# A change to a kernel

A Trainium2 kernel in Tile for eight cores. Each change is traced through the code before it is run; then its result is given, and at the end why.

## The inputs

From the reference program:

~~~python
kernel_name = 'mk_xattn_seq_d2_seqx_r4_a4f9e6'
~~~

The reference program's inputs, by name, type and shape, before any split over the cores:

~~~text
x: bfloat16 [2, 1024, 256]
ctx_1024: bfloat16 [2, 77, 256]
L0_xattn_Wq: bfloat16 [256, 256]
L0_xattn_bq: bfloat16 [256]
L0_xattn_Wk: bfloat16 [256, 256]
L0_xattn_bk: bfloat16 [256]
L0_xattn_Wv: bfloat16 [256, 256]
L0_xattn_bv: bfloat16 [256]
L1_xattn_sa_in_w: bfloat16 [768, 256]
L1_xattn_sa_in_b: bfloat16 [768]
L1_xattn_sa_out_w: bfloat16 [256, 256]
L1_xattn_sa_out_b: bfloat16 [256]
L1_xattn_ln1_g: bfloat16 [256]
L1_xattn_ln1_b: bfloat16 [256]
L1_xattn_cq_w: bfloat16 [256, 256]
L1_xattn_cq_b: bfloat16 [256]
L1_xattn_ck_w: bfloat16 [256, 256]
L1_xattn_ck_b: bfloat16 [256]
L1_xattn_cv_w: bfloat16 [256, 256]
L1_xattn_cv_b: bfloat16 [256]
L1_xattn_co_w: bfloat16 [256, 256]
L1_xattn_co_b: bfloat16 [256]
L1_xattn_ln2_g: bfloat16 [256]
L1_xattn_ln2_b: bfloat16 [256]
L1_xattn_w1: bfloat16 [1024, 256]
L1_xattn_b1: bfloat16 [1024]
L1_xattn_w2: bfloat16 [256, 1024]
L1_xattn_b2: bfloat16 [256]
L1_xattn_ln3_g: bfloat16 [256]
L1_xattn_ln3_b: bfloat16 [256]
~~~

## The kernel

This version passes the check below.

~~~python
import functools
from concourse import mybir, bass
from concourse.masks import make_identity
from concourse.libnrt import (
    TRN2_NUM_CORES_PER_NODE,
    PhysicalAddress,
    get_dma_mask_from_physical,
    logical_to_physical_core_id,
)
from concourse.kernels.custom_comms.operand import DstId, remote_transfer
F32 = mybir.dt.float32
BF = mybir.dt.bfloat16
I32 = mybir.dt.int32
AF = mybir.ActivationFunctionType
ALU = mybir.AluOpType
AX = mybir.AxisListType
EN = mybir.EngineType
NODE = TRN2_NUM_CORES_PER_NODE
KC = 77
EPS = 1e-5
BIG = 1e30
def input_shard_spec():
    return {
        "x": ("core_a", ("core_b", "hbm"), None),
        "ctx_1024": ("core_a", None, None),
    }
@functools.cache
def exchange_plan(node_id_4):
    phys_of = [logical_to_physical_core_id(lg, node_id_4, trn_type="TRN2") for lg in range(NODE)]
    progs = {}
    for lg, ps in enumerate(phys_of):
        chip = lg - lg % 8
        rank = lg % 8
        taken, writes = 0, []
        for x in (1, 2, 3):
            pd = phys_of[chip + (rank ^ x)]
            free = get_dma_mask_from_physical(ps, pd) & ~taken
            mine = [e for e in range(16) if free >> e & 1][:5]
            assert len(mine) == 5
            engines = sum(1 << e for e in mine)
            taken |= engines
            writes.append((x - 1, pd, engines))
        progs[ps] = writes
    return progs
def kernel(tc, ins, outs):
    nc = tc.nc
    with (
        tc.sbuf_pool(name="cst", bufs=1) as cst,
        tc.sbuf_pool(name="pp", bufs=4) as pp,
        tc.sbuf_pool(name="sm", bufs=2) as sm,
        tc.psum_pool(name="psS", bufs=2) as psS,
        tc.psum_pool(name="psO", bufs=2) as psO,
        tc.psum_pool(name="psM", bufs=2) as psM,
    ):
        xrk = cst.tile([128, 2, 3, 256], BF, name="xrk")
        xrv = cst.tile([128, 2, 3, 272], BF, name="xrv")
        every = cst.tile([128, 2, 8, 256], BF, name="every")
        with tc.collective(replica_groups=[list(range(8))], shared_outs=[xrk[:], xrv[:], every[:]], sems=6) as cc:
            body(tc, nc, ins, outs, cst, pp, sm, psS, psO, psM, xrk, xrv, every, cc)
def body(tc, nc, ins, outs, cst, pp, sm, psS, psO, psM, xrk, xrv, every, cc):
    L0 = lambda n: ins["L0_xattn_" + n]
    L1 = lambda n: ins["L1_xattn_" + n]
    mtile = lambda shape, dt, nm: psM.tile(shape, dt, name=nm, tag="M")
    s2tile = lambda shape, dt, nm: psS.tile(shape, dt, name=nm, tag="S")
    omk = lambda shape, dt, nm: psO.tile(shape, dt, name=nm, tag="O")
    otile = lambda: psO.tile([128, 16, 17], F32, name="O", tag="O")
    U32 = mybir.dt.uint32
    row1 = lambda ap: ap.rearrange("(o n) -> o n", o=1)
    two = lambda ap: ap.rearrange("(a b) -> a b", b=128)
    sab = L1("sa_in_b")
    x_sb = cst.tile([128, 2, 256], BF, name="x_sb")
    wq_n = cst.tile([128, 2, 256], BF, name="wq_n")
    ctx_sb = cst.tile([KC, 256], BF, name="ctx_sb")
    wk_n = cst.tile([128, 2, 256], BF, name="wk_n")
    wv = cst.tile([128, 2, 256], BF, name="wv")
    vA_ = cst.tile([4, 128], BF, name="vecsA")
    vL_ = cst.tile([8, 128], BF, name="vecsL")
    vB_ = cst.tile([14, 128], BF, name="vecsB")
    bvB = cst.tile([KC, 256], BF, name="bvB")
    nc.sync.dma_start(out=x_sb[:], in_=ins["x"][0].rearrange("(t p) d -> p t d", p=128))
    nc.scalar.dma_start(out=wq_n[:], in_=L0("Wq").rearrange("(c p) o -> p c o", p=128))
    nc.sync.dma_start(out=vA_[0:2, :], in_=two(L0("bq")))
    nc.sync.dma_start(out=vA_[2:4, :], in_=two(L0("bk")))
    nc.scalar.dma_start(out=ctx_sb[:], in_=ins["ctx_1024"][0])
    nc.sync.dma_start(out=wk_n[:], in_=L0("Wk").rearrange("(c p) o -> p c o", p=128))
    nc.sync.dma_start(out=wv[:], in_=L0("Wv").rearrange("(c p) o -> p c o", p=128))
    def load_nat(name, a, d, eng):
        t = cst.tile([128, a, d], BF, name=name + "_n")
        eng.dma_start(out=t[:], in_=L1(name).rearrange("(a p) d -> p a d", p=128))
        return t
    sa_n = load_nat("sa_in_w", 6, 256, nc.sync)
    ck_n = load_nat("ck_w", 2, 256, nc.sync)
    so_n = load_nat("sa_out_w", 2, 256, nc.sync)
    cq_n = load_nat("cq_w", 2, 256, nc.sync)
    cv_n = load_nat("cv_w", 2, 256, nc.sync)
    co_n = load_nat("co_w", 2, 256, nc.sync)
    w1_n = load_nat("w1", 8, 256, nc.sync)
    w2_n = load_nat("w2", 2, 1024, nc.sync)
    b1r = cst.tile([4, 2, 128], BF, name="b1r")
    for i, ap in enumerate((L1("cq_b"), L1("ck_b"), sab[512:768], L1("ln2_g"), L1("ln2_b"), L1("ln3_g"), L1("ln3_b"))):
        nc.sync.dma_start(out=vB_[2 * i:2 * i + 2, :], in_=two(ap))
    biasB = cst.tile([128, 4, 256], BF, name="biasB")
    for r, n in enumerate(("sa_out_b", "cv_b", "co_b", "b2")):
        nc.sync.dma_start(out=biasB[:, r, :], in_=row1(L1(n)).to_broadcast([128, 256]))
    nc.sync.dma_start(out=b1r[:], in_=L1("b1").rearrange("(f k m) -> k f m", f=2, k=4))
    sel4 = cst.tile([4, 4, 128], BF, name="sel4")
    zf = cst.tile([128, 512], BF, name="zf")
    nc.vector.memset(zf[:].bitcast(U32), 0)
    dum = cst.tile([1, 1], F32, name="dum")
    nc.vector.memset(dum[:], 0.0)
    ident = cst.tile([128, 128], BF, name="ident")
    make_identity(nc, ident[:])
    nident = cst.tile([128, 128], BF, name="nident")
    wqM = cst.tile([128, 2, 2, 2, 128], BF, name="wqM")
    saT = cst.tile([128, 2, 768], BF, name="saT")
    cqT = cst.tile([128, 2, 256], BF, name="cqT")
    nc.vector.memset(wqM[:].bitcast(U32), 0)
    ones_c = cst.tile([128, 1], BF, name="ones_c")
    nc.vector.memset(ones_c[:], 1.0)
    vA0 = cst.tile([KC, 16, 17], BF, name="vA0")
    nc.vector.memset(vA0[:, :, 16:17], 1.0)
    kvk = [cst.tile([128, 256], BF, name=f"kvk{t}") for t in range(2)]
    kvv = [cst.tile([128, 272], BF, name=f"kvv{t}") for t in range(2)]
    kT_v = lambda ap: ap.rearrange("p (h n) -> p h n", h=2)
    vA_v = lambda ap: ap.rearrange("p (h e) -> p h e", e=17)
    for t in range(2):
        nc.vector.memset(vA_v(kvv[t][:])[:, :, 16:17], 1.0)
    vA1 = cst.tile([KC, 16, 17], BF, name="vA1")
    nc.vector.memset(vA1[:, :, 16:17], 1.0)
    neghalf = cst.tile([128, 1], F32, name="neghalf")
    ebase = cst.tile([128, 1], F32, name="ebase")
    nc.vector.memset(neghalf[:], -0.5)
    nc.vector.memset(ebase[:], 1.2840254166877414)
    nc.gpsimd.dma_start(out=bvB[:], in_=row1(L0("bv")).to_broadcast([KC, 256]))
    nc.gpsimd.dma_start(out=vL_[4:6, :], in_=two(L1("ln1_g")))
    nc.gpsimd.dma_start(out=vL_[6:8, :], in_=two(L1("ln1_b")))
    nc.gpsimd.dma_start(out=vL_[0:4, :], in_=two(sab[0:512]))
    unpad = lambda ap: ap.rearrange("p (h e) -> p h e", e=16)
    par = lambda ap, e: ap.rearrange("p a (j e d) -> p a j e d", e=2, d=16)[:, :, :, e, :]
    with tc.manual_schedule(engines={EN.PE, EN.Activation, EN.DVE}):
        def fill(mk, n, w=512):
            f = mk([128, 512], F32, "fill")
            for _ in range(n):
                nc.tensor.matmul(f[:, 0:w], lhsT=zf[:, 0:128], rhs=zf[:, 0:w], start=True, stop=True)
        fill(mtile, 4)
        fill(mtile, 1, 256)
        nc.scalar.activation(dum[:], dum[:], AF.Exp)
        mE = cst.tile([128, 2], F32, name="mE")
        m8 = cst.tile([128, 8], F32, name="m8")
        nc.vector.reduce_sum(mE[:], ident[:].rearrange("p (j e d) -> p e j d", e=2, d=16), axis=AX.XY)
        xT = cst.tile([128, 2, 2, 128], BF, name="xT")
        px = mtile([128, 2, 2, 128], BF, "px")
        for t in range(2):
            for c in range(2):
                nc.tensor.transpose(px[:, t, c, :], x_sb[:, t, c * 128:(c + 1) * 128], ident[:])
        nc.vector.tensor_copy(xT[:], px[:])
        for e in range(2):
            (nc.vector.tensor_copy if e else nc.scalar.copy)(
                par(wqM[:, :, :, e, :].rearrange("p c h n -> p (c h) n"), e),
                par(wq_n[:].rearrange("p c (h n) -> p (c h) n", h=2), e))
        fill(mtile, 1)
        pvec = omk([128, 4], BF, "pvec")
        nc.tensor.transpose(pvec[:], vA_[:], ident[0:4, 0:4])
        colA = cst.tile([128, 2, 2], F32, name="colA")
        nc.vector.tensor_copy(colA[:].rearrange("p a b -> p (a b)"), pvec[:])
        colQ = cst.tile([128, 2, 2], F32, name="colQ")
        nc.vector.tensor_tensor(out=colQ[:], in0=colA[:, 0].unsqueeze(2).to_broadcast([128, 2, 2]),
                                in1=mE[:].unsqueeze(1).to_broadcast([128, 2, 2]), op=ALU.mult)
        def qproj(ps, t, hf):
            for e in range(2):
                for c in range(2):
                    nc.tensor.matmul(ps[:, e, :], lhsT=wqM[:, c, hf, e, :], rhs=xT[:, t, c, :], start=(c == 0), stop=(c == 1))
        def addcol(out, ps, cols, act):
            n = out.shape[1]
            if act:
                for g in range(n):
                    nc.scalar.activation(out[:, g, :], ps[:, g, :], AF.Identity, bias=cols[:, g:g + 1])
            else:
                nc.vector.tensor_tensor(out=out, in0=ps, in1=cols.unsqueeze(2).to_broadcast([128, n, out.shape[2]]), op=ALU.add)
        qT0 = [cst.tile([128, 2, 2, 128], BF, name=f"qT0_{t}") for t in range(2)]
        kT0 = cst.tile([128, 2, KC], BF, name="kT0")
        pqs = [[mk([128, 2, 128], F32, "pq") for mk in (s2tile, omk)] for t in range(2)]
        ctxT = cst.tile([128, 2, KC], BF, name="ctxT")
        qproj(pqs[0][0], 0, 0)
        addcol(qT0[0][:, 0], pqs[0][0][:], colQ[:, 0], False)
        pc = mtile([128, 2, 128], BF, "pc")
        for c in range(2):
            nc.tensor.transpose(pc[:, c, 0:KC], ctx_sb[:, c * 128:(c + 1) * 128], ident[0:KC, 0:KC])
        nc.scalar.copy(ctxT[:], pc[:, :, 0:KC])
        qproj(pqs[0][1], 0, 1)
        addcol(qT0[0][:, 1], pqs[0][1][:], colQ[:, 1], True)
        pk = mtile([128, 2, KC], F32, "pk")
        for hf in range(2):
            for c in range(2):
                nc.tensor.matmul(pk[:, hf, :], lhsT=wk_n[:, c, hf * 128:(hf + 1) * 128], rhs=ctxT[:, c, :], start=(c == 0), stop=(c == 1))
        addcol(kT0[:], pk[:], colA[:, 1], False)
        for hf in range(2):
            qproj(pqs[1][hf], 1, hf)
        def scores(S, np_, kT, q, jp):
            for hf in range(2):
                for b in range(2):
                    c0 = b * 512 + hf * 256
                    r = slice(64 * jp + 32 * b, 64 * jp + 32 * b + 32)
                    nc.tensor.matmul(S[0:np_, c0:c0 + 256], lhsT=kT[r, hf, :],
                                     rhs=q[r, hf, :, :].rearrange("p e n -> p (e n)"),
                                     start=True, stop=True, tile_position=(64 * jp + 32 * b, 0))
        def pvmm(O, Pm, np_, vA, jp, start, last):
            for hf in range(2):
                for b in range(2):
                    for e in range(2):
                        h = 8 * hf + 4 * jp + 2 * b + e
                        c0 = b * 512 + hf * 256 + e * 128
                        nc.tensor.matmul(O[:, h, :], lhsT=Pm[0:np_, c0:c0 + 128], rhs=vA[:, h, :],
                                         start=start, stop=start or (last and hf + b + e == 3))
        def expu(S, np_):
            Pm = pp.tile([128, 1024], BF, name="Pm")
            nc.scalar.activation(Pm[0:np_, :], S[0:np_, :], AF.Exp, scale=0.25)
            return Pm
        def step(gen, n=1):
            for _ in range(n):
                if next(gen, "end") == "end":
                    return False
            return True
        ckT = cst.tile([128, 2, 256], BF, name="ckT")
        cvT = cst.tile([128, 2, 256], BF, name="cvT")
        soT = cst.tile([128, 2, 256], BF, name="soT")
        coT = cst.tile([128, 2, 256], BF, name="coT")
        w1T = cst.tile([128, 2, 1024], BF, name="w1T")
        w2T = cst.tile([128, 8, 256], BF, name="w2T")
        colL = cst.tile([128, 8], F32, name="colL")
        bd = cst.tile([128, 2, 8, KC], BF, name="bd")
        colB = cst.tile([128, 14], F32, name="colB")
        colBb = cst.tile([128, 14], BF, name="colBb")
        kT1 = cst.tile([128, 2, KC], BF, name="kT1")
        cbB = biasB[:, 2:4, :]
        x1 = cst.tile([128, 2, 256], F32, name="x1")
        def evac(out, in_, act):
            (nc.scalar.copy if act else nc.vector.tensor_copy)(out, in_)
        def prep_sa():
            for c in range(2):
                pt = mtile([128, 6, 128], BF, "pt")
                for o in range(6):
                    nc.tensor.transpose(pt[:, o, :], sa_n[:, o, c * 128:(c + 1) * 128], ident[:])
                evac(saT[:, c, :], pt[:].rearrange("p a n -> p (a n)"), True)
                yield
            pvl = s2tile([128, 8], BF, "pvl")
            nc.tensor.transpose(pvl[:], vL_[:], ident[0:8, 0:8])
            nc.vector.tensor_copy(colL[:], pvl[:])
            yield
        def wT(nat, na, nd, out, act, mk=mtile):
            k = max(1, 4 // na)
            for c0 in range(0, nd, k):
                kk = min(k, nd - c0)
                pt = mk([128, kk, na, 128], BF, "pt")
                for c in range(kk):
                    for o in range(na):
                        nc.tensor.transpose(pt[:, c, o, :], nat[:, o, (c0 + c) * 128:(c0 + c + 1) * 128], ident[:])
                evac(out[:, c0:c0 + kk, :], pt[:].rearrange("p c a n -> p c (a n)"), act)
                yield
        def prep_a():
            pvb = mtile([128, 14], BF, "pvecB")
            nc.tensor.transpose(pvb[:], vB_[:], ident[0:14, 0:14])
            nc.vector.tensor_copy(colB[:], pvb[:])
            nc.vector.tensor_copy(colBb[:], pvb[:])
            yield
            pk1 = mtile([128, 2, KC], F32, "pk1")
            for hf in range(2):
                for c in range(2):
                    nc.tensor.matmul(pk1[:, hf, :], lhsT=ckT[:, c, hf * 128:(hf + 1) * 128], rhs=ctxT[:, c, :], start=(c == 0), stop=(c == 1))
            nc.vector.tensor_tensor(out=kT1[:], in0=pk1[:], in1=colB[:, 2:4].unsqueeze(2).to_broadcast([128, 2, KC]), op=ALU.add)
            for hf in range(2):
                nc.gpsimd.tensor_tensor(out=bd[:, hf], in0=kT1[:, hf, :].unsqueeze(1).to_broadcast([128, 8, KC]),
                                        in1=m8[:].unsqueeze(2).to_broadcast([128, 8, KC]), op=ALU.mult)
            yield
            pb = mtile([128, 256], F32, "prso")
            for c in range(2):
                nc.tensor.matmul(pb[:], lhsT=colBb[:, 4 + c:5 + c].to_broadcast([128, 128]), rhs=soT[:, c, :], start=(c == 0), stop=(c == 1))
            rsoB = cst.tile([128, 256], F32, name="rsoB")
            nc.vector.tensor_tensor(out=rsoB[:], in0=pb[:], in1=biasB[:, 0, :], op=ALU.add)
            for t in range(2):
                nc.gpsimd.tensor_tensor(out=x1[:, t, :], in0=x1[:, t, :], in1=rsoB[:], op=ALU.add)
            yield
        def prep_b():
            pv1 = mtile([KC, 256], F32, "pv1")
            for c in range(2):
                nc.tensor.matmul(pv1[:], lhsT=ctxT[:, c, :], rhs=cvT[:, c, :], start=(c == 0), stop=(c == 1))
            nc.vector.tensor_tensor(out=vA1[:, :, 0:16], in0=unpad(pv1[:]), in1=unpad(biasB[0:KC, 1, :]), op=ALU.add)
            yield
        def prep_w():
            for c in range(2):
                for o0 in range(0, 8, 4):
                    pt = mtile([128, 4, 128], BF, "pt")
                    for o in range(4):
                        nc.tensor.transpose(pt[:, o, :], w1_n[:, o0 + o, c * 128:(c + 1) * 128], ident[:])
                    nc.vector.tensor_copy(w1T[:, c, o0 * 128:(o0 + 4) * 128], pt[:].rearrange("p a n -> p (a n)"))
                    yield
            yield from wT(w2_n, 2, 8, w2T, False)
        def prep_all():
            yield from wT(co_n, 2, 2, coT, False)
            yield from prep_a()
            yield from prep_b()
            yield from prep_w()
        prep = prep_all()
        O0 = [otile() for t in range(2)]
        LU = [(t, jp) for t in range(2) for jp in range(2)]
        Ss, Ps = {}, {}
        psa = prep_sa()
        def l0_S(i):
            t, jp = LU[i]
            Ss[i] = s2tile([128, 1024], F32, "S")
            scores(Ss[i], KC, kT0, qT0[t], jp)
        def l0_PV(i):
            t, jp = LU[i]
            pvmm(O0[t], Ps[i], KC, vA0, jp, True, False)
        l0_S(0)
        l0_S(1)
        Ps[0] = expu(Ss[0], KC)
        Ps[1] = expu(Ss[1], KC)
        for hf in range(2):
            addcol(qT0[1][:, hf], pqs[1][hf][:], colQ[:, hf], False)
        pv = mtile([KC, 256], F32, "pv")
        for c in range(2):
            nc.tensor.matmul(pv[:], lhsT=ctxT[:, c, :], rhs=wv[:, c, :], start=(c == 0), stop=(c == 1))
        nc.vector.tensor_tensor(out=vA0[:, :, 0:16], in0=unpad(pv[:]), in1=unpad(bvB[:]), op=ALU.add)
        nc.vector.reduce_sum(m8[:], ident[:].rearrange("p (j d) -> p j d", j=8), axis=AX.X)
        nc.vector.tensor_copy(sel4[:], ident[0:4, 0:4].unsqueeze(2).to_broadcast([4, 4, 128]))
        nc.vector.tensor_scalar(nident[:], ident[:], -1.0, None, op0=ALU.mult)
        l0_S(2)
        Ps[2] = expu(Ss[2], KC)
        l0_PV(0)
        l0_PV(1)
        l0_S(3)
        Ps[3] = expu(Ss[3], KC)
        step(psa, 2)
        l0_PV(2)
        step(wT(ck_n, 2, 2, ckT, True))
        same = exchange_plan(0) == exchange_plan(1)
        def recip(O, out):
            nc.vector.reciprocal(out, O[:, :, 16])
        def normalize(O, rc, out_ap):
            nc.vector.tensor_tensor(out=out_ap, in0=O[:, :, 0:16],
                                    in1=rc.unsqueeze(2).to_broadcast([128, 16, 16]), op=ALU.mult)
        def flag_a(sums):
            mx = sm.tile([128, 1], F32, name="mx")
            nc.vector.tensor_reduce(mx[:], sums, axis=AX.X, op=ALU.max)
            ind = sm.tile([128, 1], BF, name="ind")
            nc.vector.tensor_scalar(ind[:], mx[:], BIG, None, op0=ALU.is_gt)
            return ind
        def flag_b(ind, nm, mk=mtile):
            pf = mk([1, 1], F32, "pf")
            nc.tensor.matmul(pf[:], lhsT=ind[:], rhs=ones_c[:], start=True, stop=True)
            fl = cst.tile([1, 1], I32, name="fl_" + nm)
            nc.vector.tensor_copy(fl[:], pf[:])
            return fl
        def flag(sums, nm):
            return flag_b(flag_a(sums), nm)
        def load_flag(fl):
            return nc.values_load(fl[:], engines=[EN.PE, EN.DVE, EN.Pool, EN.SP, EN.Activation])
        def slow_attention(qsel, kTl, vAl, att):
            nk = len(kTl)
            kk = kTl[0].shape[2]
            halves = [range(k0, min(k0 + 4, nk)) for k0 in range(0, nk, 4)]
            for hf in range(2):
                with tc.For_i(0, 8, 1) as i8:
                    qs = sm.tile([128, 128], BF, name="sl_q")
                    qsel(qs, hf, i8)
                    Sl = []
                    m = sm.tile([128, 2], F32, name="sl_m")
                    for i, ks in enumerate(halves):
                        S = mtile([128, len(ks), kk], F32, "Sslow")
                        Sl.append(S)
                        for k in ks:
                            nc.tensor.matmul(S[:, k - ks[0], :], lhsT=qs[:], rhs=kTl[k][:, hf, :], start=True, stop=True)
                        nc.vector.tensor_reduce(m[:, i:i + 1], S[:], axis=AX.XY, op=ALU.max)
                    if len(halves) == 2:
                        nc.vector.tensor_tensor(out=m[:, 0:1], in0=m[:, 0:1], in1=m[:, 1:2], op=ALU.max)
                    d = sm.tile([128, nk, kk], F32, name="sl_d", tag="sl_d")
                    for i, ks in enumerate(halves):
                        nc.vector.tensor_scalar(d[:, ks[0]:ks[-1] + 1], Sl[i][:], m[:, 0:1], None, op0=ALU.subtract)
                    df = d[:].rearrange("p a b -> p (a b)")
                    Pq = sm.tile([128, nk, kk], BF, name="sl_p", tag="sl_p")
                    nc.gpsimd.tensor_tensor(out=Pq[:].rearrange("p a b -> p (a b)"), in0=ebase[:].to_broadcast([128, nk * kk]), in1=df, op=ALU.pow)
                    pt = mtile([128, nk, 128], BF, "sl_t")
                    for k in range(nk):
                        nc.tensor.transpose(pt[0:kk, k, :], Pq[:, k, :], ident[:])
                    PT = sm.tile([128, nk, 128], BF, name="sl_pt", tag="sl_pt")
                    nc.vector.tensor_copy(PT[0:kk], pt[0:kk])
                    po = mtile([128, 17], F32, "sl_o")
                    head = lambda ap: ap[:, bass.ds(8 * hf + i8, 1), :].rearrange("p f d -> p (f d)")
                    for k in range(nk):
                        nc.tensor.matmul(po[:], lhsT=PT[0:kk, k, :], rhs=head(vAl[k]), start=(k == 0), stop=(k == nk - 1))
                    rc = sm.tile([128, 1], F32, name="sl_rc")
                    nc.vector.reciprocal(rc[:], po[:, 16:17])
                    nc.vector.tensor_scalar(head(att[:]), po[:, 0:16], rc[:], None, op0=ALU.mult)
        def ln_bn(xin):
            st = sm.tile([128, 6], F32, name="st")
            nc.vector.bn_stats(st[:], xin)
            return st
        def ln_stats(xin):
            return ln_fin(ln_bn(xin))
        def ln_fin(st, ag=None, rs=None):
            if ag is None:
                ag = sm.tile([128, 2], F32, name="ag")
                rs = sm.tile([128, 1], F32, name="rs")
            nc.vector.bn_aggr(ag[:], st[:])
            ve = sm.tile([128, 1], F32, name="ve")
            nc.vector.tensor_scalar(ve[:], ag[:, 1:2], EPS, None, op0=ALU.add)
            nc.gpsimd.tensor_tensor(out=rs[:], in0=ve[:], in1=neghalf[:], op=ALU.pow)
            return ag, rs
        def ln_apply(xin, ag, rs):
            xh = sm.tile([128, 256], BF, name="xh")
            for c in range(2):
                cs = slice(c * 128, c * 128 + 128)
                nc.vector.tensor_scalar(xh[:, cs], xin[:, cs], ag[:, 0:1], rs[:], op0=ALU.subtract, op1=ALU.mult)
            return xh
        def ln_transpose(mk, xh, gcol, bcol, outT, act_half, act_all=False):
            pts = [mk([128, 128], BF, "ptl") for c in range(2)] if act_half else [mk([128, 2, 128], BF, "ptl")]
            for c in range(2):
                nc.tensor.transpose(pts[c][:] if act_half else pts[0][:, c, :], xh[:, c * 128:(c + 1) * 128], ident[:])
            for c in range(2):
                src = pts[c][:] if act_half else pts[0][:, c, :]
                if act_all or (c == 0 and act_half):
                    nc.scalar.activation(outT[:, c, :], src, AF.Identity, bias=bcol[:, c:c + 1], scale=gcol[:, c:c + 1])
                else:
                    nc.vector.tensor_scalar(outT[:, c, :], src, gcol[:, c:c + 1], bcol[:, c:c + 1], op0=ALU.mult, op1=ALU.add)
        xn1 = [cst.tile([128, 2, 128], BF, name=f"xn1_{t}") for t in range(2)]
        qb = [cst.tile([128, 2, 128], BF, name=f"qb_{t}") for t in range(2)]
        qM = [cst.tile([128, 2, 8, 128], BF, name=f"qM_{t}") for t in range(2)]
        rcs = cst.tile([128, 2, 2, 16], F32, name="rcs0")
        atts = [cst.tile([128, 16, 16], F32, name=f"att0_{t}") for t in range(2)]
        def l0_lt(t, xh, mk):
            for c in range(2):
                pt = mk([128, 128], BF, "ptl")
                nc.tensor.transpose(pt[:], xh[:, c * 128:(c + 1) * 128], ident[:])
                if c == 0 and t == 0:
                    nc.scalar.activation(xn1[t][:, c, :], pt[:], AF.Identity, bias=colL[:, 6 + c:7 + c], scale=colL[:, 4 + c:5 + c])
                else:
                    nc.vector.tensor_scalar(xn1[t][:, c, :], pt[:], colL[:, 4 + c:5 + c], colL[:, 6 + c:7 + c], op0=ALU.mult, op1=ALU.add)
        def add_x1(t):
            nc.vector.tensor_tensor(out=x1[:, t, :], in0=atts[t][:].rearrange("p h d -> p (h d)"), in1=x_sb[:, t, :], op=ALU.add)
        def l0_ind(t):
            nc.vector.tensor_copy(rcs[:, t, 1], O0[t][:, :, 16])
            return flag_a(rcs[:, t].rearrange("p a h -> p (a h)"))
        def l0_if(t, fl, ag, rs):
            rv = load_flag(fl)
            with tc.If(rv > 0):
                qa = sm.tile([128, 2, 128], BF, name="sl_qa")
                nc.vector.tensor_tensor(out=qa[:], in0=qT0[t][:, :, 0, :], in1=qT0[t][:, :, 1, :], op=ALU.add)
                slow_attention(lambda qs, hf, i8: nc.vector.tensor_scalar(qs[:], qa[:, hf, :], m8[:, bass.ds(i8, 1)], None, op0=ALU.mult),
                               [kT0[:]], [vA0[:]], atts[t])
                add_x1(t)
                ln_fin(ln_bn(x1[:, t, :]), ag, rs)
        recip(O0[0], rcs[:, 0, 0])
        normalize(O0[0], rcs[:, 0, 0], atts[0][:])
        ind0 = l0_ind(0)
        add_x1(0)
        st0 = ln_bn(x1[:, 0, :])
        l0_PV(3)
        fl0 = flag_b(ind0, "l0a", s2tile)
        ln0 = ln_fin(st0)
        step(psa)
        l0_if(0, fl0, *ln0)
        xh0 = ln_apply(x1[:, 0, :], *ln0)
        recip(O0[1], rcs[:, 1, 0])
        l0_lt(0, xh0, s2tile)
        normalize(O0[1], rcs[:, 1, 0], atts[1][:])
        ind1 = l0_ind(1)
        add_x1(1)
        st1 = ln_bn(x1[:, 1, :])
        def send(t, src, dst, sem):
            for arm in tc.SwitchCoreId([EN.Pool], n=NODE if same else 4 * NODE):
                trs = []
                for slot, pd, eng in exchange_plan(arm.node_id_4 & 1)[arm.pa.phys]:
                    pa = PhysicalAddress.from_phys(pd)
                    trs.append(remote_transfer(
                        dst_ids=[DstId(rid=pa.rid, pnc=pa.pnc)], dma_engine_mask=eng, remote_sem=sem.sem,
                        src=src[:], dst=dst[:, t, slot, :]))
                cc.remote_dma_fused(trs)
            cc.wait_inc(sem, 15, acquire=[dst[:, t]])
        class QKV:
            def __init__(self, t):
                self.t = t
                self.src = lambda c: xn1[t][:, c, :]
            def k(self):
                self.psk = mtile([128, 2, 128], F32, "pk")
                for hf in range(2):
                    for c in range(2):
                        nc.tensor.matmul(self.psk[:, hf, :], lhsT=saT[:, c, 256 + hf * 128:256 + (hf + 1) * 128], rhs=self.src(c), start=(c == 0), stop=(c == 1))
                addcol(kT_v(kvk[self.t][:]), self.psk[:], colL[:, 2:4], self.t == 0)
                send(self.t, kvk[self.t], xrk, cc.sems[self.t])
            def q(self):
                t = self.t
                psq = (mtile if t else s2tile)([128, 2, 128], F32, "pq")
                for hf in range(2):
                    for c in range(2):
                        nc.tensor.matmul(psq[:, hf, :], lhsT=saT[:, c, hf * 128:(hf + 1) * 128], rhs=self.src(c), start=(c == 0), stop=(c == 1))
                addcol(qb[t][:], psq[:], colL[:, 0:2], False)
            def qx(self, hf, nv):
                t = self.t
                for i in range(8):
                    if i < nv:
                        nc.vector.tensor_scalar(qM[t][:, hf, i, :], qb[t][:, hf, :], m8[:, i:i + 1], None, op0=ALU.mult)
                    else:
                        nc.scalar.mul(qM[t][:, hf, i, :], qb[t][:, hf, :], m8[:, i:i + 1])
            def v(self):
                psv = mtile([128, 256], F32, "pv")
                for c in range(2):
                    nc.tensor.matmul(psv[:], lhsT=self.src(c), rhs=saT[:, c, 512:768], start=(c == 0), stop=(c == 1))
                evac(vA_v(kvv[self.t][:])[:, :, 0:16], unpad(psv[:]), False)
            def send_v(self):
                send(self.t, kvv[self.t], xrv, cc.sems[2 + self.t])
        O1 = [None, None]
        def zero_O(t):
            O1[t] = otile()
            nc.tensor.matmul(O1[t][:].rearrange("p h d -> p (h d)"), lhsT=zf[:, 0:128], rhs=zf[:, 0:272], start=True, stop=False)
        p0 = QKV(0)
        p0.k()
        ln1 = ln_fin(st1)
        p0.v()
        p0.q()
        fl1 = flag_b(ind1, "l0b", s2tile)
        p0.qx(0, 5)
        l0_if(1, fl1, *ln1)
        p0.send_v()
        xh1 = ln_apply(x1[:, 1, :], *ln1)
        step(wT(cv_n, 2, 2, cvT, False))
        step(wT(so_n, 2, 2, soT, False))
        step(wT(cq_n, 2, 2, cqT, True, omk))
        kTs = [kT_v(kvk[t][:]) for t in range(2)] + [kT_v(xrk[:, t, s, :]) for t in range(2) for s in range(3)]
        vAs = [vA_v(kvv[t][:]) for t in range(2)] + [vA_v(xrv[:, t, s, :]) for t in range(2) for s in range(3)]
        x2 = cst.tile([128, 2, 256], F32, name="x2")
        x3 = cst.tile([128, 2, 256], F32, name="x3")
        x2b = cst.tile([128, 2, 256], F32, name="x2b")
        x3b = cst.tile([128, 2, 256], F32, name="x3b")
        xn2 = [cst.tile([128, 2, 128], BF, name=f"xn2_{t}") for t in range(2)]
        q2 = [cst.tile([128, 2, 128], BF, name=f"q2_{t}") for t in range(2)]
        xn3 = [cst.tile([128, 2, 128], BF, name=f"xn3_{t}") for t in range(2)]
        yo = [cst.tile([128, 256], BF, name=f"yo_{t}") for t in range(2)]
        def outproj(mk, att, wTt, xin, xout, nf=0):
            af = att[:].rearrange("p h d -> p (h d)")
            pt = mk([128, 2, 128], BF, "pto")
            for c in range(2):
                nc.tensor.transpose(pt[:, c, :], af[:, c * 128:(c + 1) * 128], ident[:])
            aT = sm.tile([128, 2, 128], BF, name="aT")
            nc.vector.tensor_copy(aT[:], pt[:])
            yield
            py = mk([128, 256], F32, "py")
            for c in range(2):
                nc.tensor.matmul(py[:], lhsT=aT[:, c, :], rhs=wTt[:, c, :], start=(c == 0), stop=(c == 1))
            nc.vector.tensor_tensor(out=xout, in0=py[:], in1=xin, op=ALU.add)
        def tail(mk, t, att, wTt, xin, xout, xoutb, bias, lc, outT, ind, arm, fine):
            split = t == 1
            op = outproj(mk, att, wTt, xin, xout)
            next(op)
            if ind is not None:
                ind = flag_a(ind())
            yield
            if ind is not None and t == 0:
                fl = flag_b(ind, f"tail_{t}", mk)
            for _ in op:
                pass
            if fine:
                yield
            st = ln_bn(xout)
            if ind is not None and t == 1:
                fl = flag_b(ind, f"tail_{t}", s2tile)
            if fine:
                yield
            ag, rs = ln_fin(st)
            nc.gpsimd.tensor_tensor(out=xoutb, in0=xout, in1=bias, op=ALU.add)
            if ind is not None:
                yield
                rv = load_flag(fl)
                with tc.If(rv > 0):
                    arm(att)
                    for _ in outproj(mtile, att, wTt, xin, xout):
                        pass
                    ln_fin(ln_bn(xout), ag, rs)
                    nc.gpsimd.tensor_tensor(out=xoutb, in0=xout, in1=bias, op=ALU.add)
                if t:
                    yield
            else:
                yield
            xh = ln_apply(xout, ag, rs)
            yield
            if ind is not None and t == 0:
                fill(mk, 1)
                yield
            ln_transpose(mk, xh, colB[:, lc:lc + 2], colB[:, lc + 2:lc + 4], outT, split)
            yield
        def sa_tail(mk, t, att, ind, arm):
            yield from tail(mk, t, att, soT, x1[:, t, :], x2[:, t, :], x2b[:, t, :], cbB[:, 0], 6, xn2[t], ind, arm, False)
        def ca_tail(mk, t, att):
            yield from tail(mk, t, att, coT, x2b[:, t, :], x3[:, t, :], x3b[:, t, :], cbB[:, 1], 10, xn3[t], None, None, t == 0)
        def attend(O):
            sums = sm.tile([128, 2, 16], F32, name="sums")
            recip(O, sums[:, 0])
            att = sm.tile([128, 16, 16], BF, name="attb")
            normalize(O, sums[:, 0], att[:])
            return att, sums
        def post(t, hooks=None):
            hook = lambda n: hooks[n]() if hooks else None
            mk = mtile
            att, sums = attend(O1[t])
            def ind():
                nc.vector.tensor_copy(sums[:, 1], O1[t][:, :, 16])
                return sums[:].rearrange("p a h -> p (a h)")
            yield
            def arm(att):
                slow_attention(lambda qs, hf, i8: nc.vector.tensor_copy(qs[:], qM[t][:, hf, bass.ds(i8, 1), :].rearrange("p j n -> p (j n)")),
                               kTs, vAs, att)
            yield from sa_tail(mk, t, att, ind, arm)
            pss = [mk([128, 128], F32, "pq2") for _ in range(2)]
            for hf in range(2):
                for c in range(2):
                    nc.tensor.matmul(pss[hf][:], lhsT=cqT[:, c, hf * 128:(hf + 1) * 128], rhs=xn2[t][:, c, :], start=(c == 0), stop=(c == 1))
            for hf in range(2):
                if t and hf:
                    nc.scalar.activation(q2[t][:, hf, :], pss[hf][:], AF.Identity, bias=colB[:, hf:hf + 1])
                else:
                    nc.vector.tensor_scalar(q2[t][:, hf, :], pss[hf][:], colB[:, hf:hf + 1], None, op0=ALU.add)
            yield
            O2 = otile()
            S2, T2, P2, m2 = {}, {}, {}, {}
            def sc(q):
                if t == 0:
                    S2[q] = mk([128, 4 * KC], F32, "S2")[:]
                elif q < 2:
                    S2[q] = mk([128, 4 * KC], F32, "S2")[:]
                elif q == 2:
                    pair = s2tile([128, 2, 512], F32, "S2")
                    S2[q], S2[q + 1] = pair[:, 0, 0:4 * KC], pair[:, 1, 0:4 * KC]
                nc.tensor.matmul(S2[q], lhsT=q2[t][:, q // 2, :],
                                 rhs=bd[:, q // 2, 4 * (q % 2):4 * (q % 2) + 4].rearrange("p h k -> p (h k)"), start=True, stop=True)
            def mx(q):
                m2[q] = sm.tile([128, 4], BF, name=f"m2_{q}")
                nc.vector.tensor_reduce(m2[q][:], S2[q].rearrange("p (h k) -> p h k", h=4), axis=AX.X, op=ALU.max)
            def pre(q):
                T2[q] = (s2tile if t and q in (0, 3) else mk)([KC, 512], F32, "T2")
                for j in range(4):
                    nc.tensor.matmul(T2[q][:, j * 128:(j + 1) * 128], lhsT=bd[:, q // 2, 4 * (q % 2) + j, :], rhs=q2[t][:, q // 2, :], start=(j == 0), stop=False)
            def sT(q):
                for j in range(4):
                    nc.tensor.matmul(T2[q][:, j * 128:(j + 1) * 128], lhsT=m2[q][:, j:j + 1].to_broadcast([128, KC]), rhs=nident[:], start=False, stop=(j == 3))
            def ex(q):
                P2[q] = sm.tile([KC, 512], BF, name=f"P2_{q}")
                nc.scalar.activation(P2[q][:], T2[q][:], AF.Exp, scale=0.25)
            def pvh(q):
                for j in range(4):
                    h = 4 * q + j
                    nc.tensor.matmul(O2[:, h, :], lhsT=P2[q][:, j * 128:(j + 1) * 128], rhs=vA1[:, h, :], start=True, stop=True)
            if t == 0:
                for q in range(4):
                    if q == 0:
                        sc(0)
                        mx(0)
                        yield
                    else:
                        pvh(q - 1)
                    pre(q)
                    sT(q)
                    if q < 3:
                        sc(q + 1)
                        mx(q + 1)
                    yield
                    ex(q)
                    yield
                pvh(3)
                yield
            else:
                for q in range(4):
                    sc(q)
                pre(0)
                for q in range(4):
                    mx(q)
                hook(2)
                sT(0)
                ex(0)
                for q in range(1, 4):
                    pre(q)
                    sT(q)
                    ex(q)
                hook(0)
                for q in range(4):
                    pvh(q)
                nc.scalar.activation(dum[:], dum[:], AF.Gelu)
                hook(1)
            att, _ = attend(O2)
            yield
            yield from ca_tail(omk if t else mk, t, att)
        hT = [cst.tile([128, 8, 128], BF, name=f"hT_{t}") for t in range(2)]
        def ffn0(phs):
            for f2 in range(2):
                nc.tensor.matmul(phs[f2], lhsT=b1r[:, f2, :], rhs=sel4[:].rearrange("p a n -> p (a n)"), start=True, stop=False)
            return phs
        def ffn1(t, phs, f2):
            for c in range(2):
                for f in range(4 * f2, 4 * f2 + 4):
                    nc.tensor.matmul(phs[f // 4][:, (f % 4) * 128:(f % 4 + 1) * 128], lhsT=w1T[:, c, f * 128:(f + 1) * 128], rhs=xn3[t][:, c, :], start=False, stop=(c == 1 and f % 4 == 3))
        def ffn2(t, phs):
            for f0, n in ((0, 4), (4, 2), (6, 2)) if t else ((0, 4), (4, 4)):
                c0 = (f0 % 4) * 128
                nc.scalar.activation(hT[t][:, f0:f0 + n, :].rearrange("p a n -> p (a n)"), phs[f0 // 4][:, c0:c0 + 128 * n], AF.Gelu)
        def ffn3a(mk):
            return mk([128, 256], F32, "pyf")
        def ffn3b(t, py):
            for f in range(8):
                nc.tensor.matmul(py[:], lhsT=hT[t][:, f, :], rhs=w2T[:, f, :], start=(f == 0), stop=(f == 7))
        def ffn3c(t, py):
            nc.vector.tensor_tensor(out=yo[t][:], in0=py[:], in1=x3b[:, t, :], op=ALU.add)
            of = outs[0].rearrange("b s d -> (b s) d").rearrange("(r t p) d -> p t r d", t=2, p=128)
            cc.remote_dma_broadcast_einops(every[:, t], yo[t][:], remote_sem=cc.sems[4 + t], repeat="R p f -> S p R f")
            cc.wait_inc(cc.sems[4 + t], 16, acquire=[every[:, t]])
            nc.sync.dma_start(out=of[:, t], in_=every[:, t])
        U = [(t, k, hf) for t in range(2) for ks in ((0, 2, 3, 4), (1, 5, 6, 7)) for hf in range(2) for k in ks]
        def S_of(i):
            t, k, hf = U[i]
            S = s2tile([128, 1024], F32, "S")
            for b in range(2):
                nc.tensor.matmul(S[:, 512 * b:512 * b + 512], lhsT=kTs[k][:, hf, :],
                                 rhs=qM[t][:, hf, 4 * b:4 * b + 4, :].rearrange("p i n -> p (i n)"), start=True, stop=True)
            return S
        S = {0: S_of(0)}
        P = {}
        posts = []
        def do_pv(i):
            t, k, hf = U[i]
            Pm = P.pop(i)
            for a in range(8):
                h = 8 * hf + a
                nc.tensor.matmul(O1[t][:, h, :], lhsT=Pm[:, a * 128:(a + 1) * 128], rhs=vAs[k][:, h, :],
                                 start=False, stop=(i in (15, 31) and a == 7))
        p1 = QKV(1)
        pvn = 0
        for i in range(32):
            if i == 15:
                zero_O(1)
            if i + 1 < 32:
                S[i + 1] = S_of(i + 1)
            P[i] = expu(S.pop(i), 128)
            if i == 0:
                l0_lt(1, xh1, mtile)
                zero_O(0)
                p0.qx(1, 8)
            if i == 1:
                p1.k()
            if i == 2:
                p1.v()
                p1.send_v()
            if i == 3:
                p1.q()
            if i in (6, 7):
                p1.qx(i - 6, 8)
            while pvn < (i if i > 6 else i - 1):
                do_pv(pvn)
                pvn += 1
                if pvn == 16:
                    q0 = post(0)
            if pvn >= 16:
                step(q0)
            elif i > 1:
                step(prep)
        while step(prep):
            pass
        fill(s2tile, 1)
        do_pv(31)
        ph = {}
        def ffn_a():
            pt = s2tile([128, 2, 512], F32, "ph")
            while step(q0):
                pass
            ph[0] = ffn0([pt[:, 0, :], pt[:, 1, :]])
        def ffn_b():
            ffn1(0, ph[0], 0)
            ffn1(0, ph[0], 1)
            ffn2(0, ph[0])
        p1 = post(1, (ffn_a, ffn_b, lambda: step(q0)))
        step(p1)
        step(q0, 2)
        fill(s2tile, 2)
        step(p1)
        fill(s2tile, 1)
        step(q0)
        step(p1)
        fill(s2tile, 3)
        step(p1)
        step(p1)
        step(q0)
        fill(s2tile, 1)
        step(p1)
        step(q0)
        step(p1)
        step(q0)
        fill(s2tile, 1)
        step(p1)
        step(p1)
        step(p1)
        py0 = ffn3a(s2tile)
        ffn3b(0, py0)
        ph1 = ffn0([mtile([128, 512], F32, "ph")[:] for _ in range(2)])
        fill(s2tile, 2)
        ffn3c(0, py0)
        while step(p1):
            pass
        ffn1(1, ph1, 0)
        ffn1(1, ph1, 1)
        ffn2(1, ph1)
        py1 = ffn3a(s2tile)
        ffn3b(1, py1)
        ffn3c(1, py1)
~~~

## The check

Each version is built for the chip and then run in the instruction-level simulator with its race detector on. The run must end, and the outputs must be finite and agree with the reference within bounds. A version can fail by a data race, a semaphore race, a deadlock, NaN or inf, wrong values, a read of memory that it has not written, or a refusal by the build. The simulator fills memory that was never written with NaN and refuses most reads of bytes that still belong to an earlier tile. Tile gives a tile its slot at its first write; tiles of one tag take their slots in the order in which the code first writes them, while other ready work may be reordered; a deadlock over slots is found when the kernel is built.

## Change 1, to the kernel above

~~~diff
--- before.py
+++ after.py
@@ -247,7 +247,7 @@
             nc.tensor.transpose(pvl[:], vL_[:], ident[0:8, 0:8])
             nc.vector.tensor_copy(colL[:], pvl[:])
             yield
-        def wT(nat, na, nd, out, act, mk=mtile):
+        def wT(nat, na, nd, out, act, mk=mtile, late=False):
             k = max(1, 4 // na)
             for c0 in range(0, nd, k):
                 kk = min(k, nd - c0)
@@ -255,6 +255,8 @@
                 for c in range(kk):
                     for o in range(na):
                         nc.tensor.transpose(pt[:, c, o, :], nat[:, o, (c0 + c) * 128:(c0 + c + 1) * 128], ident[:])
+                if late:
+                    yield
                 evac(out[:, c0:c0 + kk, :], pt[:].rearrange("p c a n -> p c (a n)"), act)
                 yield
         def prep_a():
@@ -296,6 +298,7 @@
                     yield
             yield from wT(w2_n, 2, 8, w2T, False)
         def prep_all():
+            yield from wT(cq_n, 2, 2, cqT, False)
             yield from wT(co_n, 2, 2, coT, False)
             yield from prep_a()
             yield from prep_b()
@@ -333,7 +336,6 @@
         Ps[3] = expu(Ss[3], KC)
         step(psa, 2)
         l0_PV(2)
-        step(wT(ck_n, 2, 2, ckT, True))
         same = exchange_plan(0) == exchange_plan(1)
         def recip(O, out):
             nc.vector.reciprocal(out, O[:, :, 16])
@@ -409,9 +411,7 @@
             return ag, rs
         def ln_apply(xin, ag, rs):
             xh = sm.tile([128, 256], BF, name="xh")
-            for c in range(2):
-                cs = slice(c * 128, c * 128 + 128)
-                nc.vector.tensor_scalar(xh[:, cs], xin[:, cs], ag[:, 0:1], rs[:], op0=ALU.subtract, op1=ALU.mult)
+            nc.vector.tensor_scalar(xh[:], xin, ag[:, 0:1], rs[:], op0=ALU.subtract, op1=ALU.mult)
             return xh
         def ln_transpose(mk, xh, gcol, bcol, outT, act_half, act_all=False):
             pts = [mk([128, 128], BF, "ptl") for c in range(2)] if act_half else [mk([128, 2, 128], BF, "ptl")]
@@ -419,7 +419,7 @@
                 nc.tensor.transpose(pts[c][:] if act_half else pts[0][:, c, :], xh[:, c * 128:(c + 1) * 128], ident[:])
             for c in range(2):
                 src = pts[c][:] if act_half else pts[0][:, c, :]
-                if act_all or (c == 0 and act_half):
+                if act_all or (c == 1 and act_half):
                     nc.scalar.activation(outT[:, c, :], src, AF.Identity, bias=bcol[:, c:c + 1], scale=gcol[:, c:c + 1])
                 else:
                     nc.vector.tensor_scalar(outT[:, c, :], src, gcol[:, c:c + 1], bcol[:, c:c + 1], op0=ALU.mult, op1=ALU.add)
@@ -432,15 +432,12 @@
             for c in range(2):
                 pt = mk([128, 128], BF, "ptl")
                 nc.tensor.transpose(pt[:], xh[:, c * 128:(c + 1) * 128], ident[:])
-                if c == 0 and t == 0:
+                if c == 1 and t == 0:
                     nc.scalar.activation(xn1[t][:, c, :], pt[:], AF.Identity, bias=colL[:, 6 + c:7 + c], scale=colL[:, 4 + c:5 + c])
                 else:
                     nc.vector.tensor_scalar(xn1[t][:, c, :], pt[:], colL[:, 4 + c:5 + c], colL[:, 6 + c:7 + c], op0=ALU.mult, op1=ALU.add)
         def add_x1(t):
             nc.vector.tensor_tensor(out=x1[:, t, :], in0=atts[t][:].rearrange("p h d -> p (h d)"), in1=x_sb[:, t, :], op=ALU.add)
-        def l0_ind(t):
-            nc.vector.tensor_copy(rcs[:, t, 1], O0[t][:, :, 16])
-            return flag_a(rcs[:, t].rearrange("p a h -> p (a h)"))
         def l0_if(t, fl, ag, rs):
             rv = load_flag(fl)
             with tc.If(rv > 0):
@@ -450,22 +447,38 @@
                                [kT0[:]], [vA0[:]], atts[t])
                 add_x1(t)
                 ln_fin(ln_bn(x1[:, t, :]), ag, rs)
-        recip(O0[0], rcs[:, 0, 0])
+        def flag_mx(sums):
+            mx = sm.tile([128, 1], F32, name="mx")
+            nc.vector.tensor_reduce(mx[:], sums, axis=AX.X, op=ALU.max)
+            return mx
+        def flag_ind(mx):
+            ind = sm.tile([128, 1], BF, name="ind")
+            nc.vector.tensor_scalar(ind[:], mx[:], BIG, None, op0=ALU.is_gt)
+            return ind
+        def l0_sum(t):
+            recip(O0[t], rcs[:, t, 0])
+            nc.vector.tensor_copy(rcs[:, t, 1], O0[t][:, :, 16])
+        rfl = lambda t: rcs[:, t].rearrange("p a h -> p (a h)")
+        l0_sum(0)
         normalize(O0[0], rcs[:, 0, 0], atts[0][:])
-        ind0 = l0_ind(0)
+        mx0 = flag_mx(rfl(0))
         add_x1(0)
+        ind0 = flag_ind(mx0)
         st0 = ln_bn(x1[:, 0, :])
-        l0_PV(3)
         fl0 = flag_b(ind0, "l0a", s2tile)
         ln0 = ln_fin(st0)
+        l0_PV(3)
+        l0_if(0, fl0, *ln0)
+        step(wT(ck_n, 2, 2, ckT, True))
         step(psa)
-        l0_if(0, fl0, *ln0)
         xh0 = ln_apply(x1[:, 0, :], *ln0)
-        recip(O0[1], rcs[:, 1, 0])
+        l0_sum(1)
         l0_lt(0, xh0, s2tile)
+        fill(mtile, 2)
         normalize(O0[1], rcs[:, 1, 0], atts[1][:])
-        ind1 = l0_ind(1)
+        mx1 = flag_mx(rfl(1))
         add_x1(1)
+        ind1 = flag_ind(mx1)
         st1 = ln_bn(x1[:, 1, :])
         def send(t, src, dst, sem):
             for arm in tc.SwitchCoreId([EN.Pool], n=NODE if same else 4 * NODE):
@@ -517,15 +530,18 @@
         p0.k()
         ln1 = ln_fin(st1)
         p0.v()
+        fl1 = flag_b(ind1, "l0b", s2tile)
         p0.q()
-        fl1 = flag_b(ind1, "l0b", s2tile)
+        g1 = wT(cv_n, 2, 2, cvT, False, late=True)
+        g2 = wT(so_n, 2, 2, soT, False, late=True)
+        step(g1)
+        step(g2)
         p0.qx(0, 5)
         l0_if(1, fl1, *ln1)
         p0.send_v()
         xh1 = ln_apply(x1[:, 1, :], *ln1)
-        step(wT(cv_n, 2, 2, cvT, False))
-        step(wT(so_n, 2, 2, soT, False))
-        step(wT(cq_n, 2, 2, cqT, True, omk))
+        step(g1)
+        step(g2)
         kTs = [kT_v(kvk[t][:]) for t in range(2)] + [kT_v(xrk[:, t, s, :]) for t in range(2) for s in range(3)]
         vAs = [vA_v(kvv[t][:]) for t in range(2)] + [vA_v(xrv[:, t, s, :]) for t in range(2) for s in range(3)]
         x2 = cst.tile([128, 2, 256], F32, name="x2")
@@ -553,17 +569,13 @@
             op = outproj(mk, att, wTt, xin, xout)
             next(op)
             if ind is not None:
-                ind = flag_a(ind())
-            yield
-            if ind is not None and t == 0:
-                fl = flag_b(ind, f"tail_{t}", mk)
+                fl = flag_b(ind, f"tail_{t}", s2tile if t else mk)
+            yield
             for _ in op:
                 pass
             if fine:
                 yield
             st = ln_bn(xout)
-            if ind is not None and t == 1:
-                fl = flag_b(ind, f"tail_{t}", s2tile)
             if fine:
                 yield
             ag, rs = ln_fin(st)
@@ -592,19 +604,18 @@
             yield from tail(mk, t, att, soT, x1[:, t, :], x2[:, t, :], x2b[:, t, :], cbB[:, 0], 6, xn2[t], ind, arm, False)
         def ca_tail(mk, t, att):
             yield from tail(mk, t, att, coT, x2b[:, t, :], x3[:, t, :], x3b[:, t, :], cbB[:, 1], 10, xn3[t], None, None, t == 0)
-        def attend(O):
+        def attend(O, flag=False):
             sums = sm.tile([128, 2, 16], F32, name="sums")
             recip(O, sums[:, 0])
+            if flag:
+                nc.vector.tensor_copy(sums[:, 1], O[:, :, 16])
             att = sm.tile([128, 16, 16], BF, name="attb")
             normalize(O, sums[:, 0], att[:])
-            return att, sums
+            return att, flag_ind(flag_mx(sums[:].rearrange("p a h -> p (a h)"))) if flag else None
         def post(t, hooks=None):
             hook = lambda n: hooks[n]() if hooks else None
             mk = mtile
-            att, sums = attend(O1[t])
-            def ind():
-                nc.vector.tensor_copy(sums[:, 1], O1[t][:, :, 16])
-                return sums[:].rearrange("p a h -> p (a h)")
+            att, ind = attend(O1[t], True)
             yield
             def arm(att):
                 slow_attention(lambda qs, hf, i8: nc.vector.tensor_copy(qs[:], qM[t][:, hf, bass.ds(i8, 1), :].rearrange("p j n -> p (j n)")),
@@ -782,7 +793,7 @@
         fill(s2tile, 1)
         step(q0)
         step(p1)
-        fill(s2tile, 3)
+        fill(s2tile, 4)
         step(p1)
         step(p1)
         step(q0)
~~~

### Trace

1. The hunks in order.
   - `wT` gains `late`, which adds a `yield` between the transposes into `pt` and the `evac`.
   - `prep_all` now begins with `wT(cq_n, 2, 2, cqT, False)`, tag M.
   - `step(wT(ck_n, ...))` moves from after `l0_PV(2)` to after `l0_if(0, ...)`.
   - `ln_apply` becomes one DVE instruction over 256 columns.
   - `ln_transpose` and `l0_lt` give ScalarE `c == 1` instead of `c == 0`.
   - `l0_ind` is replaced by `flag_mx`, `flag_ind`, `l0_sum` and `rfl`, over `rcs`, `mx` and `ind`.
   - In the tile-0 block, `l0_PV(3)` follows `ln_fin`, and `step(psa)` follows the If. `fill(mtile, 2)` is added.
   - Around `p0`: `fl1` precedes `p0.q()`. `g1` and `g2` (cv, so; `late=True`, tag M) are stepped once before `l0_if(1, ...)` and once after it. The cq step is removed there.
   - `tail` takes a ready `ind` and calls `flag_b` before the first `yield`.
   - `attend` takes `flag` and returns `att, ind`.
   - One `fill(s2tile, 3)` becomes 4.

2. PSUM slots, needed for the rest. The tag S holds [128, 1024] fp32, 4 KiB, so 2 slots take 4 banks. The tag O holds [128, 16, 17] fp32, 1088 B, padded to a bank, so 2 banks. The tag M has at most 2 KiB (512 fp32, or `sl_t` 8×128 bf16), so 2 banks. The total is 8 of the 8 banks the Trainium skill gives (PSUM — Partial Sum Buffer). M has exactly two slots, and no growth is possible.

3. `ln_apply`: `xh[:]` is [128, 256] bf16, `xin` is `x1[:, t, :]` or `x2[:, t, :]`, both [128, 256] fp32 in SBUF. The two scalars `ag[:, 0:1]` and `rs[:]` are both fp32, as the shared-dtype rule needs. The arithmetic equals the two half instructions. Closed.

4. `c == 1` on ScalarE: with `split`, `pts` has two separate tiles, so each engine reads its own bank. In `l0_lt` each `pt` is its own tile too. The bias and scale columns are indexed by `c`. Closed by `colL[:, 6 + c:7 + c]`.

5. Tile-0 order. `l0_sum(0)` writes `rcs[:, 0, 0]` and `rcs[:, 0, 1]`, so `flag_mx(rfl(0))` reads 32 written values. `O0[0]` was filled by `l0_PV(0)` and `l0_PV(1)`, both earlier. `l0_PV(3)` writes `O0[1]` before `l0_sum(1)` reads it. `colL` is written by `step(psa)` and first read in `l0_lt(0, ...)`, after it. `l0_if(0)` reads `m8`, `qT0`, `kT0`, `vA0`, all written above. Closed.

6. Are M slots free at `l0_if(0)`? The earlier M tiles are `pv`, evacuated into `vA0`, and the two `pt` of `prep_sa`, evacuated by ScalarE in the same step. All readers precede the If. `slow_attention` with `nk = 1` writes `Sslow`, `sl_t`, `sl_o` in turn, each read before its slot is needed again. No cycle there. The ck `pt` comes after the If and is evacuated in the same step.

7. cqT moved into `prep`. First trip: `step(prep)` at i = 2 writes the cq `pt` and the copy into `cqT`. The first reader is the `pq2` matmul in `post(0)`, created when pvn reaches 16. `ckT` is read by `prep_a`, now stepped at i = 5 at the latest, and is written before the loop. `soT` and `cvT` are also written before the loop by the second `step(g1)` and `step(g2)`. `x1 += rsoB` comes by i = 6, while `post(0)` first steps at about i = 16. Closed.

8. `attend(O, flag=False)` returns a pair, since the conditional expression covers only the second element. `attend(O2)` gives `(att, None)`. `tail` builds `fl` when `ind is not None`, before its If, for both values of t. For t = 1 it takes an S slot freed by the copy inside `flag_b`. Closed by `nc.vector.tensor_copy(fl[:], pf[:])`.

9. The late generators. For cv, `na = 2`, `nd = 2`, so `k = 2`, `kk = 2` and there is one trip. The first `step(g1)` does `pt = mk([128, kk, na, 128], BF, "pt")` with `mk=mtile`, four transposes, and stops at `if late: yield`. The first write has given that `pt` one M slot. `step(g2)` does the same for `so_n` and takes the other.
   Were earlier M tiles out of the way? `psk` is read by `addcol`, the `psv` tile by `evac`; `psq` is S for t = 0, and `fl1` uses S. So both M slots go to the two `pt` tiles without trouble, and their only reader is the `evac` of the second step.

10. What runs between the two steps? `p0.qx(0, 5)` takes no PSUM. Then `l0_if(1, fl1, *ln1)` opens `with tc.If(rv > 0)` and calls `slow_attention`, which writes `S = mtile([128, len(ks), kk], F32, "Sslow")`, then `sl_t` and `sl_o`, all of tag M. Question: can `Sslow` get a slot? Both are held by the g1 and g2 `pt`. A release depends on all accessors, and the last accessor is `evac(out[:, c0:c0 + kk, :], ...)` on DVE with `act=False`.

11. Can that `evac` come before the If? It is issued by `step(g1)` and `step(g2)` after `xh1 = ln_apply(...)`, hence after the If in code. DVE is in `tc.manual_schedule(engines={EN.PE, EN.Activation, EN.DVE})`, so DVE keeps the written order, and an If is scheduled as a unit whose inside cannot be interleaved with outside work. The `Sslow` matmul waits for a slot, the DVE reduce inside the If waits for the matmul, and the evacuations wait behind the If.

12. Does it matter that the flag is zero at run time? The slot is assigned when the kernel is built, for the instructions inside the If whether or not they are taken. The wait is therefore in the schedule on any input. In the version before, the cv and so steps came after the If and each evacuated its own `pt` at once, so this hold did not exist.

13. The remaining places. `fill(mtile, 2)` after `l0_lt(0, ...)` writes tiles with no reader, released after the matmul. `fill(s2tile, 4)` adds one such tile; the S tiles before it have their readers already issued. In `post(0)` the tail If runs with `pto`, `pf` and `py` already consumed, and every `prep` step evacuates what it opened.

14. Weighing. Operands, dtypes and first writes close. The one fault is certain on every schedule: two M slots held across `l0_if(1)` by `g1` and `g2`, with the If needing M. The forecast is a deadlock over PSUM slots, found when the kernel is built, before any simulation.

Verdict before the run: it deadlocks (chance of passing: 4 in 100).

### Result

The version deadlocked.

~~~text
concourse.bass_interp.DeadlockException: Deadlock detected!
Tile Sslow_703 (needed by I-685, BassTileConditionalBlock from kernel.py::443) is waiting for a slot of tag 'M' of pool 'psM' (bufs=2); all of that tag's slots are held by pt_660, pt_665.
If the tiles on a line above must be live at the same time, raise bufs= for their tag or give some of them another tag.
Core 0, ins I-888, InstTensorScalarPtr from kernel.py::414 deadlocked waiting for instruction I-753, InstBNStatsAggregate from kernel.py::407 to complete in instruction I-888
Core 0, ins I-888, InstTensorScalarPtr from kernel.py::414 deadlocked waiting for instruction I-750, InstTensorTensor from kernel.py::440 to complete in instruction I-888
Core 0, ins I-888, InstTensorScalarPtr from kernel.py::414 deadlocked waiting for instruction I-756, InstTensorTensor from kernel.py::410 to complete in instruction I-888
Core 0, ins I-888, InstTensorScalarPtr from kernel.py::414 deadlocked waiting for instruction I-685, BassTileConditionalBlock from kernel.py::443 to start in instruction I-888
Core 0, ins I-889, InstTensorCopy from kernel.py::238 deadlocked waiting for instruction I-888, InstTensorScalarPtr from kernel.py::414 to start in instruction I-889
Core 0, ins I-890, InstTensorCopy from kernel.py::238 deadlocked waiting for instruction I-889, InstTensorCopy from kernel.py::238 to start in instruction I-890
Core 0, ins I-906, InstMatmult from kernel.py::731 deadlocked waiting for instruction I-685, BassTileConditionalBlock from kernel.py::443 to start in instruction I-906
Core 0, ins I-907, InstMatmult from kernel.py::731 deadlocked waiting for instruction I-906, InstMatmult from kernel.py::731 to start in instruction I-907
Core 0, ins I-909, InstMatmult from kernel.py::731 deadlocked waiting for instruction I-907, InstMatmult from kernel.py::731 to start in instruction I-909
Core 0, ins I-909, InstMatmult from kernel.py::731 d
~~~

## Trying a fix

Steps 9 to 11 found it: pt_660 and pt_665 are the `g1` and `g2` tiles, Sslow_703 is needed by the If I-685, and copies I-889 and I-890 queue behind I-888. The message's end is cut. Tag O supplies two slots, idle between `O0` and `O1`.

~~~diff
--- before.py
+++ after.py
@@ -533,6 +533,6 @@
         fl1 = flag_b(ind1, "l0b", s2tile)
         p0.q()
-        g1 = wT(cv_n, 2, 2, cvT, False, late=True)
-        g2 = wT(so_n, 2, 2, soT, False, late=True)
+        g1 = wT(cv_n, 2, 2, cvT, False, omk, late=True)
+        g2 = wT(so_n, 2, 2, soT, False, omk, late=True)
         step(g1)
         step(g2)
~~~

Each `pt` is 1 KiB and fits a bank of tag O. Both `O0` tiles have had their last reads before the transposes, the If uses no tag O, and `zero_O(0)` comes after both evacuations. The If then finds both M slots free. PSUM stays at 8 banks. The remaining risk is a second fault in the moved flags or the added cq step, though their operands and slots recount cleanly. Chance of passing: 91 in 100.

The patched version passed the check.

The pass confirms that tag O gives both `pt` tiles a slot without starving the block, and shows no second fault; it proves none of the change's other hunks alone, and the patched version was not run on a chip. For the check the patch cures the fault: `late=True` and the written order stay. It gives up only idle slots of tag O between `O0` and `O1`.

## Why change 1 failed

The rule: tiles of one tag share `bufs` slots, and each slot stays held until its tile's last accessor. A conditional block is scheduled as one unit, so the slots its inside needs must come free without work that is ordered after the block. The code sets `bufs=2` for `psM`. Before change 1, the cv and so steps followed `l0_if(1, ...)` and evacuated each tile at once.

On a chip. The build stops while the instructions are being ordered, so no program exists and nothing reaches a chip.

The trace in hindsight. The forecast was right. Steps 9 to 11 decided it, and they hold.

Step 3 is false in "`xin` is `x1[:, t, :]` or `x2[:, t, :]`": `ca_tail` also passes `x3[:, t, :]`, likewise [128, 256] F32, so its conclusion stands. Step 13 is false in "`fill(s2tile, 4)` adds one such tile" and in "writes tiles" for `fill(mtile, 2)`: `fill` makes one tile per call, so the former adds one matmul and the latter one tile with two matmuls. Step 6 lists the earlier M tiles incompletely: the first `fill` tiles, `px`, `pc` and `pk` are of tag M too, but the last three are copied out before the block and `fill` has no reader, so its conclusion stands.

The patched version keeps the `cqT`, `ln_apply`, ScalarE-half and flag changes and passed the check together with them.

To carry over. When a tile stays open across a conditional block, as it does here after a generator is split, count the slots of its tag that the block itself needs, even if its condition is false at run time. Then check whether the instruction that frees the open tiles is ordered after the block.
